# A change to a kernel

A Trainium2 kernel in raw Bass for eight cores. Each change is traced through the code before it is run; then its result is given, and at the end why.

## The inputs

From the reference program:

~~~python
kernel_name = 'mk_prb_d1_jaxref_1024_ba21f0'
def setup_inputs(seed: int = 0):
    np.random.seed(seed)
    _w = jnp.asarray
    def _L0_attn_setup():
        import jax, jax.numpy as jnp
        import numpy as np
        D_MODEL = 1024
        N_HEADS = 16
        HEAD_DIM = D_MODEL // N_HEADS
        ROPE_BASE = 10000.0
        def _rope_tables(T, dtype=jnp.float32):
            half = HEAD_DIM // 2
            inv_freq = 1.0 / ROPE_BASE ** (jnp.arange(0, HEAD_DIM, 2, dtype=jnp.float32) / HEAD_DIM)
            t = jnp.arange(T, dtype=jnp.float32)
            freqs = jnp.einsum('i,j->ij', t, inv_freq)
            return (jnp.cos(freqs).astype(dtype), jnp.sin(freqs).astype(dtype))
        def _apply_rotary(x, cos, sin):
            B, T, H, D = x.shape
            xr = x.reshape(B, T, H, D // 2, 2)
            x0, x1 = (xr[..., 0], xr[..., 1])
            c = cos[None, :, None, :]
            s = sin[None, :, None, :]
            out = jnp.stack([x0 * c - x1 * s, x0 * s + x1 * c], axis=-1)
            return out.reshape(B, T, H, D)
        key = jax.random.key(seed)
        ks = jax.random.split(key, 5)
        x = jax.random.normal(ks[0], (4, 1024, D_MODEL), dtype=jnp.float32)
        init = 1.0 / np.sqrt(D_MODEL)
        Wq = jax.random.uniform(ks[1], (D_MODEL, D_MODEL), jnp.float32, -init, init)
        Wk = jax.random.uniform(ks[2], (D_MODEL, D_MODEL), jnp.float32, -init, init)
        Wv = jax.random.uniform(ks[3], (D_MODEL, D_MODEL), jnp.float32, -init, init)
        Wo = jax.random.uniform(ks[4], (D_MODEL, D_MODEL), jnp.float32, -init, init)
        return {'x': x, 'Wq': Wq, 'Wk': Wk, 'Wv': Wv, 'Wo': Wo}
    _L0_attn_in = _L0_attn_setup()
    def _L0_ffn_setup():
        import jax, jax.numpy as jnp
        import numpy as np
        EMB_DIM = 1024
        HIDDEN = int(2 / 3 * 4 * EMB_DIM)
        NUM_EXPERTS = 8
        TOP_K = 2
        B, S = (4, 1024)
        key = jax.random.key(seed)
        ks = jax.random.split(key, 5)
        sc = 1.0 / np.sqrt(EMB_DIM)
        sh = 1.0 / np.sqrt(HIDDEN)
        return {'x': jax.random.normal(ks[0], (B, S, EMB_DIM), dtype=jnp.float32), 'Wg': jax.random.normal(ks[1], (NUM_EXPERTS, EMB_DIM), dtype=jnp.float32) * sc, 'W1': jax.random.normal(ks[2], (NUM_EXPERTS, HIDDEN, EMB_DIM), dtype=jnp.float32) * sc, 'W2': jax.random.normal(ks[3], (NUM_EXPERTS, HIDDEN, EMB_DIM), dtype=jnp.float32) * sc, 'W3': jax.random.normal(ks[4], (NUM_EXPERTS, EMB_DIM, HIDDEN), dtype=jnp.float32) * sh}
    _L0_ffn_in = _L0_ffn_setup()
    _d = {
        "L0_attn_x": _L0_attn_in["x"],
        "L0_attn_Wq": _L0_attn_in["Wq"],
        "L0_attn_Wk": _L0_attn_in["Wk"],
        "L0_attn_Wv": _L0_attn_in["Wv"],
        "L0_attn_Wo": _L0_attn_in["Wo"],
        "L0_ffn_Wg": _L0_ffn_in["Wg"],
        "L0_ffn_W1": _L0_ffn_in["W1"],
        "L0_ffn_W2": _L0_ffn_in["W2"],
        "L0_ffn_W3": _L0_ffn_in["W3"],
    }
    _x0 = _d["L0_attn_x"]
    _d["L0_attn_x"] = jax.random.normal(jax.random.fold_in(jax.random.key(seed), 1), (8, 2048, 1024), dtype=_x0.dtype)
    del _x0
    return _d
~~~

## The kernel

This version passes the check below. Parts that the changes do not touch are left out, as marked.

~~~python
import contextlib
import numpy as np
import concourse.bacc as bacc
import concourse.bass as bass
import concourse.mybir as mybir
from concourse.bass_utils import run_bass_kernel_spmd
F32 = mybir.dt.float32
BF16 = mybir.dt.bfloat16
I32 = mybir.dt.int32
AF = mybir.ActivationFunctionType
ALU = mybir.AluOpType
AX = mybir.AxisListType
T = 2048
D = 1024
KC = 8
NB = 16
NT = 4
NHP = 8
E = 8
HCH = 22
EPS = 1e-5
SCALE = 0.125
NBLK = 39
SLOTS = NBLK * 128
NPAIR = 20
NGRP = 5
HG = ((0, 6), (6, 12), (12, 17), (17, 22))
NQUAD = 10
NH = 8
NPT = 10
LAG = 2
A_XN = 0
A_QA = 32768
A_KA = 65536
A_V = 98304
A_AO = 131584
A_W = 164352
A_PT = 180736
A_C1 = 190976
A_TMP = 193536
A_KEEP = 211968
A_END = 212800
A_XW = 180736
A_RES = 188928
A_AOT = 197120
A_XG = 32768
# ... lines 47 to 49 left out
A_SCR = 202752
A_HQ = (194560, 129024, 200704)
A_CMB = 145408
def n_ch(q):
    return (q + 4) // 4
def groups_until(q, h):
    return sum(NH * n_ch(i) for i in range(q)) + h * n_ch(q)
def group_at(g):
    q = sum(groups_until(i, NH) <= g for i in range(NB))
    g -= groups_until(q, 0)
    return q, g // n_ch(q), g % n_ch(q)
def quad_blocks(q):
    return range(q * 4, min(q * 4 + 4, NBLK))
NPAIRS = HCH * NPAIR
NUNIT = 8 * NBLK
CH_HALF = sum(NH * n_ch(q) + 1 for q in range(NB))
GR_HALF = sum(NH * n_ch(q) for q in range(NB))
def build_nc():
# ... lines 68 to 70 left out
    wqk_l = dt("wqk_l", [2, 128, 8192], F32, kind="ExternalInput").ap()
# ... lines 72 to 86 left out
    mr_d = dt("mr_d", [2 * NB, NH, 256], BF16).ap()
    w3_b = dt("w3_b", [2, HCH, 128, 4096], BF16).ap()
    with contextlib.ExitStack() as ctx:
        en = ctx.enter_context
        base = (nc.sbuf_base + 31) // 32 * 32
        en(nc.sbuf_tensor("arena", [128, A_END], mybir.dt.uint8))
        def at(name, shape, dtype, off):
            return nc.alloc_sbuf_tensor_at(name, shape, dtype, offset=base + off)
# ... lines 95 to 109 left out
        qa = at("qa", [128, NH * T], BF16, A_QA)
        ka = at("ka", [128, NH * T], BF16, A_KA)
# ... lines 112 to 114 left out
        wqk = at("wqk", [128, 8192], BF16, A_W)
        wo = [at(f"wo{i}", [128, D], BF16, A_W + i * 2048) for i in range(NHP)]
        pt = [at(f"pt{i}", [128, 512], BF16, A_PT + i * 1024) for i in range(NPT)]
        tri = at("tri_s", [128, 256], BF16, A_C1)
        i128f = at("i128f", [128, 128], F32, A_C1 + 512)
        cmx = at("cmx", [128, 128], F32, A_C1 + 1024)
        nm = at("nm", [128, 32], F32, A_C1 + 1536)
        rinv = at("rinv", [128, 8], F32, A_C1 + 1664)
        mrow = at("mrow", [8, 256], BF16, A_C1 + 1728)
        i128b = at("i128b", [128, 128], BF16, A_KEEP)
# ... lines 125 to 146 left out
        pp = en(nc.psum_tensor("pp", [128, 4096], F32))
        def sem(n):
            return en(nc.semaphore(n))
        c_i128f, c_tri, c_wgr, c_rc = sem("c_i128f"), sem("c_tri"), sem("c_wgr"), sem("c_rc")
        c_ct, c_st, c_i128b = sem("c_ct"), sem("c_st"), sem("c_i128b")
        d_x = [sem(f"d_x{g}") for g in range(4)]
        d_wqk, d_wv = sem("d_wqk"), sem("d_wv")
        d_wo, d_zero, d_scat, d_xgT = sem("d_wo"), sem("d_zero"), sem("d_scat"), sem("d_xgT")
        d_mr, d_mw = sem("d_mr"), sem("d_mw")
        d_xw = (sem("d_xw0"), sem("d_xw1"))
        d_res = (sem("d_res0"), sem("d_res1"))
        d_w12 = (sem("d_w120"), sem("d_w121"))
# ... lines 159 to 169 left out
        g_zero, g_ones = sem("g_zero"), sem("g_ones")
# ... lines 171 to 175 left out
        p_qk, p_qt, p_v, p_s1, p_s2, p_pv = (sem("p_qk"), sem("p_qt"), sem("p_v"), sem("p_s1"),
                                             sem("p_s2"), sem("p_pv"))
        v_rps, v_rp, v_mx, v_nm, v_ao = sem("v_rps"), sem("v_rp"), sem("v_mx"), sem("v_nm"), sem("v_ao")
        a_qt, a_v, a_ex, a_aot = sem("a_qt"), sem("a_v"), sem("a_ex"), sem("a_aot")
# ... lines 180 to 184 left out
        qa_ht = qa[:].rearrange("p (h t) -> p h t", h=NH)
        ka_ht = ka[:].rearrange("p (h t) -> p h t", h=NH)
        va_bh = va[:].rearrange("p (b h c) -> p b h c", b=NB, h=16)
        ao_bh = ao[:].rearrange("p (b h c) -> p b h c", b=NB, h=16)
# ... lines 189 to 193 left out
        def _(e):
# ... lines 195 to 203 left out
            e.wait_ge(g_zero, 1)
            for j in range(NBLK):
                e.dma_start(xg[j * 128:(j + 1) * 128, :], zt[:]).then_inc(d_zero, 16)
            n_mx = 0
            for half in range(2):
                n_mx += NH * n_ch(0) + n_ch(1) + 1
                for qb in range(NB):
                    if qb > 0:
                        n_mx += (NH - 1) * n_ch(qb) + (n_ch(qb + 1) if qb + 1 < NB else 0) + 1
                    e.wait_ge(v_mx, n_mx)
                    e.dma_start(mr_d[half * NB + qb], mrow[:]).then_inc(d_mw, 16)
                    e.wait_ge(d_mw, 16 * (half * NB + qb + 1))
                    e.dma_start(qa_ht[64:66, :, qb * 128:(qb + 1) * 128],
                                mr_d[half * NB + qb].rearrange("h (r t) -> r h t", r=2)).then_inc(d_mr, 16)
            e.wait_ge(p_pv, 2 * GR_HALF)
            e.wait_ge(d_scat, 16 * 2 * NB)
            e.wait_ge(v_ao, 4 * NB)
            for b in range(2):
                e.dma_start(xw[b][:], x_in[b * 128:(b + 1) * 128, :]).then_inc(d_xw[b], 16)
# ... lines 223 to 244 left out
            e.wait_ge(p_h, NPAIRS)
            e.wait_ge(d_hst[0], 16 * HCH * NGRP // 2)
            e.wait_ge(d_hst[1], 16 * HCH * NGRP // 2)
            e.wait_ge(d_xgT, 16 * 8)
            n_quad = 0
            for h in range(2):
                for c0, c1 in HG:
                    for q in range(NQUAD):
                        w = len(quad_blocks(q)) * 128
                        ring = n_quad % 3
                        if n_quad >= 3:
                            po = n_quad - 3
                            e.wait_ge(p_y, (po // NQUAD) * NBLK + min((po % NQUAD) * 4 + 4, NBLK))
                        hv = hq[ring][:].rearrange("p (c t) -> p c t", c=6)
                        e.dma_start(hv[:, 0:c1 - c0, 0:w],
# ... lines 260 to 267 left out
        def _(e):
            e.memset(zt[:], 0.0).then_inc(g_zero, 1)
            e.dma_start(i128b[:], i128_in).then_inc(c_i128b, 16)
            e.dma_start(tri[:], tri_in).then_inc(c_tri, 16)
            for i in range(4):
                e.dma_start(wqk[:, i * 2048:(i + 1) * 2048],
                            wqk_l[0, :, i * 2048:(i + 1) * 2048]).then_inc(d_wqk, 16)
            e.wait_ge(v_xn, NB)
            e.wait_ge(a_xnr, NB)
            e.wait_ge(p_xt, NB)
            e.wait_ge(g_zero, 1)
            e.memset(ka[64:66, :], 1.0).then_inc(g_ones, 1)
            e.wait_ge(g_ones, 1)
            e.memset(va_bh[:, :, :, 64], 1.0).then_inc(g_ones, 1)
            e.wait_ge(v_rt, 1)
            e.wait_ge(d_zero, 16 * NBLK)
            for b in range(NB):
                for k in range(2):
                    e.indirect_dma_start(
                        xg[:, :], bass.IndirectOffsetOnAxis(ap=slots[:, k * NB + b:k * NB + b + 1], axis=0),
                        xnr[:, b * D:(b + 1) * D], None).then_inc(d_scat, 16)
            e.wait_ge(d_scat, 16 * 2 * NB)
            for i in range(4):
                e.dma_start(wv[:, i * 2048:(i + 1) * 2048],
                            wv_l[:, i * 2048:(i + 1) * 2048]).then_inc(d_wv, 16)
            e.wait_ge(p_qk, NB)
            for i in range(4):
                e.dma_start(wqk[:, i * 2048:(i + 1) * 2048],
                            wqk_l[1, :, i * 2048:(i + 1) * 2048]).then_inc(d_wqk, 16)
            for m in range(2 * HCH):
                h, c = m // HCH, m % HCH
                gh = sum(c >= c1 for _, c1 in HG)
                e.dma_start(w3_b[h, c], w3_l[h, c]).then_inc(d_cv[h * 4 + gh], 16)
            e.wait_ge(p_qk, 2 * NB)
            e.wait_ge(p_v, NB)
            for i in range(NHP):
                e.dma_start(wo[i][:], wo_r[i]).then_inc(d_wo, 16)
            for k in range(KC):
                e.dma_start(w12[0][k][:], w12_l[0, k]).then_inc(d_w12[0], 16)
            e.wait_ge(p_wo, 2 * NB)
            for c in range(1, HCH):
                if c >= 2:
                    e.wait_ge(p_h, NPAIR * (c - 1))
                for k in range(KC):
                    e.dma_start(w12[c % 2][k][:], w12_l[c, k]).then_inc(d_w12[c % 2], 16)
            e.wait_ge(d_y, 16 * NQUAD)
            e.wait_ge(a_ev, HCH * NGRP)
            for i in range(2):
                e.wait_ge(d_hst[i], 16 * HCH * NGRP // 2)
            for tb in range(NB):
                if tb >= 2:
                    e.wait_ge(d_out[tb % 2], 16 * (tb // 2))
                e.indirect_dma_start(ya[tb % 2][:], None, y_d[0][:, :], bass.IndirectOffsetOnAxis(
                    ap=slots[:, tb:tb + 1], axis=0)).then_inc(d_g[tb % 2], 16)
                e.indirect_dma_start(yb[tb % 2][:], None, y_d[0][:, :], bass.IndirectOffsetOnAxis(
                    ap=slots[:, NB + tb:NB + tb + 1], axis=0)).then_inc(d_g[tb % 2], 16)
            e.wait_ge(p_y, 7 * NBLK)
            e.wait_ge(d_y, 16 * 2 * NQUAD)
            for tb in range(NB):
                if tb >= 8:
                    e.wait_ge(d_out2[tb % 8], 16)
                e.indirect_dma_start(ya2[tb % 8][:], None, y_d[1][:, :], bass.IndirectOffsetOnAxis(
                    ap=slots[:, tb:tb + 1], axis=0)).then_inc(d_g2[tb % 8], 16)
                e.indirect_dma_start(yb2[tb % 8][:], None, y_d[1][:, :], bass.IndirectOffsetOnAxis(
                    ap=slots[:, NB + tb:NB + tb + 1], axis=0)).then_inc(d_g2[tb % 8], 16)
        @block.tensor
        def _(e):
            e.wait_ge(c_i128f, 16)
            e.wait_ge(c_wgr, 16)
            def gate(b):
                e.wait_ge(v_xnf, b + 1)
                for kc in range(KC):
                    r = e.matmul(pp[:, 3584 + b * 8:3592 + b * 8],
                                 xnf[b % 2][:, kc * 128:(kc + 1) * 128],
                                 wgr[:, kc * 8:(kc + 1) * 8], start=kc == 0, stop=kc == KC - 1)
                r.then_inc(p_gate, 1)
# ... lines 344 to 370 left out
            def head_transposes(half, b):
                m = half * NB + b
                e.wait_ge(v_rp, m + 1)
                if m > 0:
                    e.wait_ge(a_qt, m)
                for i in range(16):
                    tp = pp[:, (4 + i // 8) * 512:(5 + i // 8) * 512].bitcast(BF16)
                    r = e.transpose(tp[0:64, (i % 8) * 128:(i % 8 + 1) * 128],
                                    qkr[m % 2][:, i * 64:(i + 1) * 64], i128b[:])
                r.then_inc(p_qt, 1)
            def project_qk(half):
                e.wait_ge(d_wqk, 64 * (half + 1))
                for b in range(NB):
                    m = half * NB + b
                    if b >= 2:
                        e.wait_ge(v_rps, m - 1)
                    for n in range(2):
                        o = (m % 2) * 1024 + n * 512
                        for k in range(KC):
                            r = e.matmul(pp[:, o:o + 512],
                                         xn[:, k * T + b * 128:k * T + (b + 1) * 128],
                                         wqk[:, k * 1024 + n * 512:k * 1024 + (n + 1) * 512],
                                         start=k == 0, stop=k == KC - 1)
                    r.then_inc(p_qk, 1)
                    if b > 0:
                        head_transposes(half, b - 1)
                head_transposes(half, NB - 1)
# ... lines 398 to 411 left out
            for i in range(NBLK):
                e.reg_load(reg_e[i], tab[0:1, i:i + 1])
            n1 = 0
            n2 = 0
            npv = 0
            e.wait_ge(g_ones, 2)
            e.wait_ge(a_v, NB)
            def scores(q, h):
                nonlocal n1
                for c in range(n_ch(q)):
                    w = min(512, (q + 1) * 128 - c * 512)
                    last = c == n_ch(q) - 1
                    o = (n1 % 2) * 512
                    if n1 >= 2:
                        e.wait_ge(v_mx, n1 - 1)
                    r = e.matmul(pp[:, o:o + w], qa_ht[0:64, h, q * 128:(q + 1) * 128],
                                 ka_ht[0:64, h, c * 512:c * 512 + w], start=True, stop=not last)
                    if last:
                        r = e.matmul(pp[:, o + w - 128:o + w], i128b[:], tri[:, 0:128],
                                     start=False, stop=True)
                    r.then_inc(p_s1, 1)
                    n1 += 1
            def max_rows(half, q):
                nonlocal n1
                o = (n1 % 2) * 512
                e.wait_ge(v_nm, half * NB + q + 1)
                e.wait_ge(v_mx, n1 - 1)
                e.transpose(pp[0:8, o:o + 128], nm[:, (q % 4) * 8:(q % 4) * 8 + 8],
                            i128f[:]).then_inc(p_s1, 1)
                n1 += 1
            def weighted(half, g, q, h, c):
                nonlocal npv
                s = (half * NB + q) * 2 + h // 4
                if h % 4 == 0 and c == 0 and s >= 2:
                    e.wait_ge(v_ao, s - 1)
                e.wait_ge(a_ex, g + 1)
                o = (6 + s % 2) * 512 + (h % 4) * 65
                for kb in range(c * 4, min(c * 4 + 4, q + 1)):
                    r = e.matmul(pp[:, o:o + 65], pt[g % NPT][:, (kb - c * 4) * 128:(kb - c * 4 + 1) * 128],
                                 va_bh[:, kb, half * 8 + h, :], start=kb == 0, stop=kb == q)
                r.then_inc(p_pv, 1)
                npv += 1
            def turned(half, q, h):
                nonlocal n2
                for c in range(n_ch(q)):
                    o = (2 + n2 % 4) * 512
                    if n2 >= 4:
                        e.wait_ge(a_ex, n2 - 3)
                    for kb in range(c * 4, min(c * 4 + 4, q + 1)):
                        oo = o + (kb - c * 4) * 128
                        r = e.matmul(pp[:, oo:oo + 128], ka_ht[0:66, h, kb * 128:(kb + 1) * 128],
                                     qa_ht[0:66, h, q * 128:(q + 1) * 128], start=True, stop=kb != q)
                        if kb == q:
                            r = e.matmul(pp[:, oo:oo + 128], i128b[:], tri[:, 128:256],
                                         start=False, stop=True)
                    r.then_inc(p_s2, 1)
                    n2 += 1
                    lag = n2 - 1 - LAG
                    if lag >= half * GR_HALF:
                        weighted(half, lag, *group_at(lag - half * GR_HALF))
            for half in range(2):
                if half == 1:
                    e.wait_ge(v_mx, CH_HALF)
                    e.wait_ge(a_ex, GR_HALF)
                    project_qk(1)
                    e.wait_ge(v_rps, 2 * NB)
                e.wait_ge(a_qt, (half + 1) * NB)
                for h in range(NH):
                    scores(0, h)
                for h in range(NH):
                    scores(1, h)
                    if h == 0:
                        max_rows(half, 0)
                for q in range(NB):
                    e.wait_ge(d_mr, 16 * (half * NB + q + 1))
                    for h in range(NH):
                        if q + 2 < NB:
                            scores(q + 2, h)
                        if h == 0 and q + 1 < NB:
                            max_rows(half, q + 1)
                        turned(half, q, h)
                for g in range((half + 1) * GR_HALF - LAG, (half + 1) * GR_HALF):
                    weighted(half, g, *group_at(g - half * GR_HALF))
            e.wait_ge(d_wo, 16 * NHP)
            e.wait_ge(v_mx, 2 * CH_HALF)
            def rows_out(b):
                e.wait_ge(a_aot, b + 1)
                if b >= 2:
                    e.wait_ge(v_wo, 2 * (b - 1))
                for n in range(2):
                    o = (b % 2) * 1024 + n * 512
                    for hp in range(NHP):
                        r = e.matmul(pp[:, o:o + 512], aot[b % 2][:, hp * 128:(hp + 1) * 128],
                                     wo[hp][:, n * 512:(n + 1) * 512],
                                     start=hp == 0, stop=hp == NHP - 1)
                    r.then_inc(p_wo, 1)
            e.wait_ge(a_ex, 2 * GR_HALF)
            for b in range(NB):
                e.wait_ge(v_ao, 2 * NB + 2 * (b + 1))
                if b >= 2:
                    e.wait_ge(a_aot, b - 1)
                tp = pp[:, (4 + b % 2) * 512:(5 + b % 2) * 512].bitcast(BF16)
                for hp in range(NHP):
                    r = e.transpose(tp[:, hp * 128:(hp + 1) * 128],
                                    ao[:, b * D + hp * 128:b * D + (hp + 1) * 128], i128b[:])
                r.then_inc(p_aot, 1)
                if b > 0:
# ... lines 519 to 523 left out
            def transposes(n):
                c, pi = n // NPAIR, n % NPAIR
                g = n // 4
                if pi % 4 == 0 and g >= 2:
                    e.wait_ge(a_ev, g - 1)
                e.wait_ge(v_hid, n + 1)
                tp = pp[:, (4 + g % 2) * 512:(5 + g % 2) * 512].bitcast(BF16)
                for j in range(min(2, NBLK - pi * 2)):
                    o = (pi % 4) * 256 + j * 128
                    r = e.transpose(tp[:, o:o + 128], hid[n % 4][:, j * 128:(j + 1) * 128], i128b[:])
                r.then_inc(p_tp, 1)
# ... lines 535 to 555 left out
            transposes(NPAIRS - 1)
            e.wait_ge(a_ev, HCH * NGRP)
            e.wait_ge(v_hid, NPAIRS)
            for h in range(2):
# ... lines 560 to 582 left out
        def _(e):
            def rows(b):
                e.wait_ge(v_xn, b + 1)
                e.copy(xnr[:, b * D:(b + 1) * D], xt[b][:]).then_inc(a_xnr, 1)
            def cols(b):
                e.wait_ge(v_xnf, b + 1)
                e.copy(xn_kt[:, :, b * 128:(b + 1) * 128],
                       xnf[b % 2][:].rearrange("p (k t) -> p k t", k=KC)).then_inc(a_xn, 1)
# ... lines 591 to 604 left out
            def head_evicts(half, b):
                m = half * NB + b
                e.wait_ge(p_qt, m + 1)
                tq = pp[0:64, 2048:2560].bitcast(BF16).rearrange("p (h t) -> p h t", h=NH)
                tk = pp[0:64, 2560:3072].bitcast(BF16).rearrange("p (h t) -> p h t", h=NH)
                e.activation(qa_ht[0:64, :, b * 128:(b + 1) * 128], tq, AF.Copy, scale=SCALE)
                e.copy(ka_ht[0:64, :, b * 128:(b + 1) * 128], tk).then_inc(a_qt, 1)
            n2 = 0
            for half in range(2):
                if half == 1:
                    e.wait_ge(p_s2, GR_HALF)
                    e.wait_ge(p_s1, CH_HALF)
                for b in range(NB):
                    head_evicts(half, b)
# ... lines 619 to 621 left out
                        o = (b % 2) * 1024
                        e.copy(va_bh[:, b, :, 0:64],
                               pp[:, o:o + 1024].rearrange("p (h c) -> p h c", h=16)).then_inc(a_v, 1)
                for q in range(NB):
                    for h in range(NH):
                        for c in range(n_ch(q)):
                            w = min(512, (q + 1) * 128 - c * 512)
                            e.wait_ge(p_s2, n2 + 1)
                            if n2 >= NPT:
                                e.wait_ge(p_pv, n2 - NPT + 1)
                            o = (2 + n2 % 4) * 512
                            e.activation(pt[n2 % NPT][:, 0:w], pp[:, o:o + w], AF.Exp).then_inc(a_ex, 1)
                            n2 += 1
            for b in range(NB):
                e.wait_ge(p_aot, b + 1)
# ... lines 637 to 640 left out
            def evict(g):
                w = min(1024, SLOTS - (g % NGRP) * 1024)
                e.wait_ge(p_tp, g * 4 + 4)
                if g >= 2:
                    e.wait_ge(d_hst[g % 2], 16 * (g // 2))
                tp = pp[:, (4 + g % 2) * 512:(5 + g % 2) * 512].bitcast(BF16)
                e.copy(hst[g % 2][:, 0:w], tp[:, 0:w]).then_inc(a_ev, 1)
# ... lines 648 to 659 left out
            def store_y(h, q):
                blks = quad_blocks(q)
                e.wait_ge(v_y, (h * 4 + 3) * NBLK + blks[-1] + 1)
                e.dma_start(y_d[h][blks[0] * 128:(blks[-1] + 1) * 128, :]
                            .rearrange("(j p) n -> p j n", p=128),
                            yac_jn[:, blks[0]:blks[-1] + 1, :]).then_inc(d_y, 16)
            def load_w3(i):
                h, (c0, c1) = i // 4, HG[i % 4]
                e.wait_ge(d_cv[i], 16 * (c1 - c0))
                for cc in range(c0, c1):
                    e.dma_start(w3[i % 2][cc - c0][:], w3_b[h, cc]).then_inc(d_w3[i % 2], 16)
            e.wait_ge(p_h, NPAIRS)
            e.wait_ge(a_ev, HCH * NGRP)
            for i in range(2):
                e.wait_ge(d_hst[i], 16 * HCH * NGRP // 2)
            load_w3(1)
            for i in range(2, 5):
# ... lines 677 to 708 left out
        def _(e):
            n_step = 0
            def step(r):
                nonlocal n_step
                n_step += 1
                r.then_inc(v_step, 1)
                e.wait_ge(v_step, n_step)
            mv = lnst[:, 0:32].rearrange("p (b s) -> p b s", s=2)
            def stats(g):
                e.wait_ge(d_x[g], 16 * 4)
                for b in range(g * 4, g * 4 + 4):
                    e.bn_stats(bns[:, b * 12:b * 12 + 6], xt[b][:, 0:512])
                    r = e.bn_stats(bns[:, b * 12 + 6:b * 12 + 12], xt[b][:, 512:1024])
                step(r)
                for b in range(g * 4, g * 4 + 4):
                    r = e.bn_aggr(lnst[:, b * 2:b * 2 + 2], bns[:, b * 12:b * 12 + 12])
                step(r)
                e.tensor_scalar(lnst[:, 48 + g * 4:52 + g * 4], mv[:, g * 4:g * 4 + 4, 1], EPS, None,
                                ALU.add).then_inc(v_var, 1)
            def norm(g):
                e.wait_ge(a_sd, g + 1)
                step(e.reciprocal(lnst[:, 64 + g * 4:68 + g * 4], lnst[:, 32 + g * 4:36 + g * 4]))
                step(e.scalar_tensor_tensor(lnst[:, 80 + g * 4:84 + g * 4], mv[:, g * 4:g * 4 + 4, 0],
                                            -1.0, lnst[:, 64 + g * 4:68 + g * 4], ALU.mult, ALU.mult))
                for b in range(g * 4, g * 4 + 4):
                    e.tensor_scalar(xt[b][:], xt[b][:], lnst[:, 64 + b:65 + b], lnst[:, 80 + b:81 + b],
                                    ALU.mult, ALU.add).then_inc(v_xn, 1)
            def gather_cols(b):
                e.wait_ge(p_xt, b + 1)
                if b >= 2:
                    e.wait_ge(p_gate, b - 1)
                    e.wait_ge(a_xn, b - 1)
                o = (b % 2) * 1024
                e.tensor_copy(xnf[b % 2][:], pp[:, o:o + 1024]).then_inc(v_xnf, 1)
# ... lines 743 to 749 left out
            def be(i):
                return rt[i][:, 0:128].rearrange("p (b e) -> p b e", e=8)
            def cb(a):
                return a.unsqueeze(2).to_broadcast([128, NB, 8])
# ... lines 754 to 806 left out
            def rope(half):
                for b in range(NB):
                    m = half * NB + b
                    ps = pp[:, (m % 2) * 1024:(m % 2) * 1024 + 1024]
                    cs = cst[:, b * 32:(b + 1) * 32].unsqueeze(1).to_broadcast([128, 32, 32])
                    sn = snt[:, b * 64:(b + 1) * 64].rearrange("p (s f) -> p s f", s=2)
                    pg = ps.rearrange("p (g s f) -> p g s f", g=16, s=2)
                    tg = t2[:].rearrange("p (g s f) -> p g s f", g=16, s=2)
                    e.wait_ge(p_qk, m + 1)
                    e.tensor_tensor(t1[:].rearrange("p (g f) -> p g f", g=32),
                                    ps.rearrange("p (g f) -> p g f", g=32), cs, ALU.mult)
                    for s in range(2):
                        r = e.tensor_tensor(tg[:, :, s, :], pg[:, :, 1 - s, :],
                                            sn[:, s, :].unsqueeze(1).to_broadcast([128, 16, 32]), ALU.mult)
                    r.then_inc(v_rps, 1)
                    e.wait_ge(v_rps, m + 1)
                    if m >= 2:
                        e.wait_ge(p_qt, m - 1)
                    e.tensor_tensor(qkr[m % 2][:], t1[:], t2[:], ALU.add).then_inc(v_rp, 1)
                    e.wait_ge(v_rp, m + 1)
            n1 = 0
            cm_hc = cmx[:].rearrange("p (s h c) -> p s h c", s=4, h=NH)
            def maxima(q, h):
                nonlocal n1
                for c in range(n_ch(q)):
                    w = min(512, (q + 1) * 128 - c * 512)
                    o = (n1 % 2) * 512
                    e.wait_ge(p_s1, n1 + 1)
                    e.reduce_max(cm_hc[:, q % 4, h, c:c + 1], pp[:, o:o + w], axis=AX.X).then_inc(v_mx, 1)
                    n1 += 1
            def neg_max(q):
                e.wait_ge(v_mx, n1)
                e.reduce_max(nm[:, (q % 4) * 8:(q % 4) * 8 + 8], cm_hc[:, q % 4, :, 0:n_ch(q)],
                             axis=AX.X, negate=True).then_inc(v_nm, 1)
            def max_rows(half, q):
                nonlocal n1
                o = (n1 % 2) * 512
                e.wait_ge(p_s1, n1 + 1)
                if half * NB + q >= 1:
                    e.wait_ge(d_mw, 16 * (half * NB + q))
                step(e.tensor_copy(mrow[0:8, 0:128], pp[0:8, o:o + 128]))
                e.tensor_tensor(mrow[0:8, 128:256], pp[0:8, o:o + 128], mrow[0:8, 0:128],
                                ALU.subtract).then_inc(v_mx, 1)
                n1 += 1
            def attended(half, q, s):
                u = (half * NB + q) * 2 + s
                e.wait_ge(p_pv, half * GR_HALF + groups_until(q, s * 4 + 4))
                o = (6 + u % 2) * 512
                ps = pp[:, o:o + 260].rearrange("p (h c) -> p h c", h=4)
                step(e.reciprocal(rinv[:, 0:4], ps[:, :, 64]))
                e.tensor_tensor(ao_bh[:, q, half * 8 + s * 4:half * 8 + s * 4 + 4, :], ps[:, :, 0:64],
                                rinv[:, 0:4].unsqueeze(2).to_broadcast([128, 4, 64]),
                                ALU.mult).then_inc(v_ao, 1)
                e.wait_ge(v_ao, u + 1)
            for half in range(2):
                rope(half)
                for h in range(NH):
                    maxima(0, h)
                neg_max(0)
                for h in range(NH):
                    maxima(1, h)
                    if h == 0:
                        max_rows(half, 0)
                neg_max(1)
                for q in range(NB):
                    for h in range(NH):
                        if q + 2 < NB:
                            maxima(q + 2, h)
                        if h == 0 and q + 1 < NB:
                            max_rows(half, q + 1)
                        if h == 2 and q > 0:
                            attended(half, q - 1, 1)
                        if h == 6:
                            attended(half, q, 0)
                    if q + 2 < NB:
                        neg_max(q + 2)
                attended(half, NB - 1, 1)
            for b in range(NB):
                e.wait_ge(d_xw[b % 2], 16 * (b // 2 + 1))
# ... lines 886 to 903 left out
            def combine(tb):
                p = tb % 2
                e.wait_ge(d_rb[p], 16 * (tb // 2 + 1))
                e.wait_ge(d_g[p], 32 * (tb // 2 + 1))
                step(e.scalar_tensor_tensor(ya[p][:], ya[p][:], gts[:, tb:tb + 1], rb[p][:],
                                            ALU.mult, ALU.add))
                e.scalar_tensor_tensor(ya[p][:], yb[p][:], gts[:, 16 + tb:17 + tb], ya[p][:],
                                       ALU.mult, ALU.add).then_inc(v_cmb, 1)
# ... lines 912 to 938 left out
def _moving(w):
    return np.ascontiguousarray(w.T.reshape(8, 128, -1).transpose(1, 0, 2)).reshape(128, -1)
def _pairs_apart(w):
    return w.reshape(16, 32, 2, 1024).transpose(0, 2, 1, 3).reshape(1024, 1024)
def kernel(L0_attn_x, L0_attn_Wq, L0_attn_Wk, L0_attn_Wv, L0_attn_Wo,
# ... lines 944 to 954 left out
    wqk_l = np.stack([_moving(np.concatenate([Wqp[h * 512:(h + 1) * 512], Wkp[h * 512:(h + 1) * 512]]))
                      for h in range(2)])
# ... lines 957 to 959 left out
    HPAD = HCH * 128
# ... lines 961 to 983 left out
    tri = np.ascontiguousarray(np.concatenate([trineg, trineg.T], 1))
    rc = np.zeros((128, 560), np.float32)
    rc[:, 0:128] = np.tile(8.0 - np.arange(8), 16)[None, :]
    rc[:, 128:256] = np.tile(128.0 * np.arange(16), 8)[None, :]
# ... lines 988 to 1000 left out
~~~

## The check

Each version is built for the chip and then run in the instruction-level simulator with its race detector on. The run must end, and the outputs must be finite and agree with the reference within bounds. A version can fail by a data race, a semaphore race, a deadlock, NaN or inf, wrong values, a read of memory that it has not written, or a refusal by the build. The simulator fills memory that was never written with NaN and refuses most reads of bytes that still belong to an earlier tile.

## Change 1, to the kernel above

~~~diff
--- before.py
+++ after.py
@@ -29,6 +29,11 @@
 NH = 8
 NPT = 10
 LAG = 2
+ONES2 = float(np.array([0x3F803F80], np.uint32).view(np.float32)[0])
+AHEAD = 3
+ORDER = (1, 3, 6, 9, 12, 15, 14, 13, 11, 10, 8, 7, 5, 4, 2, 0)
+NC_EARLY = 12
+NC_HALF = (0, 0, 1, 1, 1, 2, 1, 2, 1, 1, 1, 1, 1, 1, 0, 0)
 A_XN = 0
 A_QA = 32768
 A_KA = 65536
@@ -50,14 +55,14 @@
 A_SCR = 202752
 A_HQ = (194560, 129024, 200704)
 A_CMB = 145408
-def n_ch(q):
-    return (q + 4) // 4
-def groups_until(q, h):
-    return sum(NH * n_ch(i) for i in range(q)) + h * n_ch(q)
+def n_ch(p):
+    return (ORDER[p] + 4) // 4 if p < NB else 0
+def groups_until(p, h):
+    return sum(NH * n_ch(i) for i in range(p)) + h * n_ch(p)
 def group_at(g):
-    q = sum(groups_until(i, NH) <= g for i in range(NB))
-    g -= groups_until(q, 0)
-    return q, g // n_ch(q), g % n_ch(q)
+    p = sum(groups_until(i, NH) <= g for i in range(NB))
+    g -= groups_until(p, 0)
+    return p, g // n_ch(p), g % n_ch(p)
 def quad_blocks(q):
     return range(q * 4, min(q * 4 + 4, NBLK))
 NPAIRS = HCH * NPAIR
@@ -152,7 +157,7 @@
         d_x = [sem(f"d_x{g}") for g in range(4)]
         d_wqk, d_wv = sem("d_wqk"), sem("d_wv")
         d_wo, d_zero, d_scat, d_xgT = sem("d_wo"), sem("d_zero"), sem("d_scat"), sem("d_xgT")
-        d_mr, d_mw = sem("d_mr"), sem("d_mw")
+        d_mr, d_mw, d_qz = (sem("d_mr0"), sem("d_mr1")), sem("d_mw"), sem("d_qz")
         d_xw = (sem("d_xw0"), sem("d_xw1"))
         d_res = (sem("d_res0"), sem("d_res1"))
         d_w12 = (sem("d_w120"), sem("d_w121"))
@@ -204,17 +209,19 @@
             e.wait_ge(g_zero, 1)
             for j in range(NBLK):
                 e.dma_start(xg[j * 128:(j + 1) * 128, :], zt[:]).then_inc(d_zero, 16)
-            n_mx = 0
             for half in range(2):
-                n_mx += NH * n_ch(0) + n_ch(1) + 1
-                for qb in range(NB):
-                    if qb > 0:
-                        n_mx += (NH - 1) * n_ch(qb) + (n_ch(qb + 1) if qb + 1 < NB else 0) + 1
-                    e.wait_ge(v_mx, n_mx)
-                    e.dma_start(mr_d[half * NB + qb], mrow[:]).then_inc(d_mw, 16)
-                    e.wait_ge(d_mw, 16 * (half * NB + qb + 1))
+                if half == 1:
+                    e.wait_ge(p_s2, GR_HALF)
+                    e.dma_start(qa[64:66, :], qa[66:68, :]).then_inc(d_qz, 16)
+                for p in range(NB):
+                    e.wait_ge(v_mx, half * CH_HALF + groups_until(p, NH) + n_ch(p + 1) + p + 1)
+                    e.dma_start(mr_d[half * NB + p], mrow[:]).then_inc(d_mw, 16)
+                    e.wait_ge(d_mw, 16 * (half * NB + p + 1))
+                    if half == 1 and p == 0:
+                        e.wait_ge(d_qz, 16)
+                    qb = ORDER[p]
                     e.dma_start(qa_ht[64:66, :, qb * 128:(qb + 1) * 128],
-                                mr_d[half * NB + qb].rearrange("h (r t) -> r h t", r=2)).then_inc(d_mr, 16)
+                                mr_d[half * NB + p].rearrange("h (r t) -> r h t", r=2)).then_inc(d_mr[p % 2], 16)
             e.wait_ge(p_pv, 2 * GR_HALF)
             e.wait_ge(d_scat, 16 * 2 * NB)
             e.wait_ge(v_ao, 4 * NB)
@@ -276,8 +283,10 @@
             e.wait_ge(a_xnr, NB)
             e.wait_ge(p_xt, NB)
             e.wait_ge(g_zero, 1)
-            e.memset(ka[64:66, :], 1.0).then_inc(g_ones, 1)
+            e.memset(qa[64:128, :].bitcast(F32), 0.0).then_inc(g_ones, 1)
             e.wait_ge(g_ones, 1)
+            e.memset(ka[64:128, :].bitcast(F32), ONES2).then_inc(g_ones, 1)
+            e.wait_ge(g_ones, 2)
             e.memset(va_bh[:, :, :, 64], 1.0).then_inc(g_ones, 1)
             e.wait_ge(v_rt, 1)
             e.wait_ge(d_zero, 16 * NBLK)
@@ -290,14 +299,32 @@
             for i in range(4):
                 e.dma_start(wv[:, i * 2048:(i + 1) * 2048],
                             wv_l[:, i * 2048:(i + 1) * 2048]).then_inc(d_wv, 16)
-            e.wait_ge(p_qk, NB)
-            for i in range(4):
-                e.dma_start(wqk[:, i * 2048:(i + 1) * 2048],
-                            wqk_l[1, :, i * 2048:(i + 1) * 2048]).then_inc(d_wqk, 16)
-            for m in range(2 * HCH):
+            def cast_w3(m):
                 h, c = m // HCH, m % HCH
                 gh = sum(c >= c1 for _, c1 in HG)
                 e.dma_start(w3_b[h, c], w3_l[h, c]).then_inc(d_cv[h * 4 + gh], 16)
+            m = 0
+            for half in range(2):
+                if half == 0:
+                    for _ in range(NC_EARLY):
+                        cast_w3(m)
+                        m += 1
+                    e.wait_ge(p_qk, NB)
+                    for i in range(4):
+                        e.dma_start(wqk[:, i * 2048:(i + 1) * 2048],
+                                    wqk_l[1, :, i * 2048:(i + 1) * 2048]).then_inc(d_wqk, 16)
+                else:
+                    e.wait_ge(p_s2, GR_HALF)
+                    for _ in range(2 * HCH - NC_EARLY - 2 * sum(NC_HALF)):
+                        cast_w3(m)
+                        m += 1
+                for p in range(NB):
+                    if NC_HALF[p] > 0:
+                        pm = min(p + 2, NB - 1)
+                        e.wait_ge(d_mr[pm % 2], 16 * (half * NB // 2 + pm // 2 + 1))
+                    for _ in range(NC_HALF[p]):
+                        cast_w3(m)
+                        m += 1
             e.wait_ge(p_qk, 2 * NB)
             e.wait_ge(p_v, NB)
             for i in range(NHP):
@@ -414,34 +441,35 @@
             n1 = 0
             n2 = 0
             npv = 0
-            e.wait_ge(g_ones, 2)
+            e.wait_ge(g_ones, 3)
             e.wait_ge(a_v, NB)
-            def scores(q, h):
+            def scores(p, h, c):
                 nonlocal n1
-                for c in range(n_ch(q)):
-                    w = min(512, (q + 1) * 128 - c * 512)
-                    last = c == n_ch(q) - 1
-                    o = (n1 % 2) * 512
-                    if n1 >= 2:
-                        e.wait_ge(v_mx, n1 - 1)
-                    r = e.matmul(pp[:, o:o + w], qa_ht[0:64, h, q * 128:(q + 1) * 128],
-                                 ka_ht[0:64, h, c * 512:c * 512 + w], start=True, stop=not last)
-                    if last:
-                        r = e.matmul(pp[:, o + w - 128:o + w], i128b[:], tri[:, 0:128],
-                                     start=False, stop=True)
-                    r.then_inc(p_s1, 1)
-                    n1 += 1
-            def max_rows(half, q):
+                q = ORDER[p]
+                w = min(512, (q + 1) * 128 - c * 512)
+                last = c == n_ch(p) - 1
+                o = (n1 % 3) * 512
+                if n1 >= 3:
+                    e.wait_ge(v_mx, n1 - 2)
+                r = e.matmul(pp[:, o:o + w], qa_ht[:, h, q * 128:(q + 1) * 128],
+                             ka_ht[:, h, c * 512:c * 512 + w], start=True, stop=not last)
+                if last:
+                    r = e.matmul(pp[:, o + w - 128:o + w], i128b[:], tri[:, 0:128],
+                                 start=False, stop=True)
+                r.then_inc(p_s1, 1)
+                n1 += 1
+            def max_rows(half, p):
                 nonlocal n1
-                o = (n1 % 2) * 512
-                e.wait_ge(v_nm, half * NB + q + 1)
-                e.wait_ge(v_mx, n1 - 1)
-                e.transpose(pp[0:8, o:o + 128], nm[:, (q % 4) * 8:(q % 4) * 8 + 8],
+                o = (n1 % 3) * 512
+                e.wait_ge(v_nm, half * NB + p + 1)
+                e.wait_ge(v_mx, n1 - 2)
+                e.transpose(pp[0:8, o:o + 128], nm[:, (p % 4) * 8:(p % 4) * 8 + 8],
                             i128f[:]).then_inc(p_s1, 1)
                 n1 += 1
-            def weighted(half, g, q, h, c):
+            def weighted(half, g, p, h, c):
                 nonlocal npv
-                s = (half * NB + q) * 2 + h // 4
+                q = ORDER[p]
+                s = (half * NB + p) * 2 + h // 4
                 if h % 4 == 0 and c == 0 and s >= 2:
                     e.wait_ge(v_ao, s - 1)
                 e.wait_ge(a_ex, g + 1)
@@ -451,45 +479,47 @@
                                  va_bh[:, kb, half * 8 + h, :], start=kb == 0, stop=kb == q)
                 r.then_inc(p_pv, 1)
                 npv += 1
-            def turned(half, q, h):
+            def turned(half, p, h, c):
                 nonlocal n2
-                for c in range(n_ch(q)):
-                    o = (2 + n2 % 4) * 512
-                    if n2 >= 4:
-                        e.wait_ge(a_ex, n2 - 3)
-                    for kb in range(c * 4, min(c * 4 + 4, q + 1)):
-                        oo = o + (kb - c * 4) * 128
-                        r = e.matmul(pp[:, oo:oo + 128], ka_ht[0:66, h, kb * 128:(kb + 1) * 128],
-                                     qa_ht[0:66, h, q * 128:(q + 1) * 128], start=True, stop=kb != q)
-                        if kb == q:
-                            r = e.matmul(pp[:, oo:oo + 128], i128b[:], tri[:, 128:256],
-                                         start=False, stop=True)
-                    r.then_inc(p_s2, 1)
-                    n2 += 1
-                    lag = n2 - 1 - LAG
-                    if lag >= half * GR_HALF:
-                        weighted(half, lag, *group_at(lag - half * GR_HALF))
+                q = ORDER[p]
+                o = (3 + n2 % 3) * 512
+                if n2 >= 3:
+                    e.wait_ge(a_ex, n2 - 2)
+                for kb in range(c * 4, min(c * 4 + 4, q + 1)):
+                    oo = o + (kb - c * 4) * 128
+                    r = e.matmul(pp[:, oo:oo + 128], ka_ht[:, h, kb * 128:(kb + 1) * 128],
+                                 qa_ht[:, h, q * 128:(q + 1) * 128], start=True, stop=kb != q)
+                    if kb == q:
+                        r = e.matmul(pp[:, oo:oo + 128], i128b[:], tri[:, 128:256],
+                                     start=False, stop=True)
+                r.then_inc(p_s2, 1)
+                n2 += 1
+                lag = n2 - 1 - LAG
+                if lag >= half * GR_HALF:
+                    weighted(half, lag, *group_at(lag - half * GR_HALF))
             for half in range(2):
                 if half == 1:
                     e.wait_ge(v_mx, CH_HALF)
                     e.wait_ge(a_ex, GR_HALF)
                     project_qk(1)
                     e.wait_ge(v_rps, 2 * NB)
+                    e.wait_ge(d_qz, 16)
                 e.wait_ge(a_qt, (half + 1) * NB)
-                for h in range(NH):
-                    scores(0, h)
-                for h in range(NH):
-                    scores(1, h)
-                    if h == 0:
-                        max_rows(half, 0)
-                for q in range(NB):
-                    e.wait_ge(d_mr, 16 * (half * NB + q + 1))
+                for i in range(-AHEAD, NB):
+                    p = i + AHEAD
+                    n_t = n_ch(i) if i >= 0 else 0
+                    if i >= 0:
+                        e.wait_ge(d_mr[i % 2], 16 * (half * NB // 2 + i // 2 + 1))
                     for h in range(NH):
-                        if q + 2 < NB:
-                            scores(q + 2, h)
-                        if h == 0 and q + 1 < NB:
-                            max_rows(half, q + 1)
-                        turned(half, q, h)
+                        if h == 0 and p == NB:
+                            max_rows(half, NB - 1)
+                        for c in range(max(n_ch(p), n_t)):
+                            if c < n_ch(p):
+                                scores(p, h, c)
+                                if h == 0 and p > 0 and c == n_ch(p) - 1:
+                                    max_rows(half, p - 1)
+                            if c < n_t:
+                                turned(half, i, h, c)
                 for g in range((half + 1) * GR_HALF - LAG, (half + 1) * GR_HALF):
                     weighted(half, g, *group_at(g - half * GR_HALF))
             e.wait_ge(d_wo, 16 * NHP)
@@ -507,7 +537,7 @@
                     r.then_inc(p_wo, 1)
             e.wait_ge(a_ex, 2 * GR_HALF)
             for b in range(NB):
-                e.wait_ge(v_ao, 2 * NB + 2 * (b + 1))
+                e.wait_ge(v_ao, 4 * NB)
                 if b >= 2:
                     e.wait_ge(a_aot, b - 1)
                 tp = pp[:, (4 + b % 2) * 512:(5 + b % 2) * 512].bitcast(BF16)
@@ -622,14 +652,14 @@
                         o = (b % 2) * 1024
                         e.copy(va_bh[:, b, :, 0:64],
                                pp[:, o:o + 1024].rearrange("p (h c) -> p h c", h=16)).then_inc(a_v, 1)
-                for q in range(NB):
+                for p in range(NB):
                     for h in range(NH):
-                        for c in range(n_ch(q)):
-                            w = min(512, (q + 1) * 128 - c * 512)
+                        for c in range(n_ch(p)):
+                            w = min(512, (ORDER[p] + 1) * 128 - c * 512)
                             e.wait_ge(p_s2, n2 + 1)
                             if n2 >= NPT:
                                 e.wait_ge(p_pv, n2 - NPT + 1)
-                            o = (2 + n2 % 4) * 512
+                            o = (3 + n2 % 3) * 512
                             e.activation(pt[n2 % NPT][:, 0:w], pp[:, o:o + w], AF.Exp).then_inc(a_ex, 1)
                             n2 += 1
             for b in range(NB):
@@ -826,60 +856,55 @@
                     e.wait_ge(v_rp, m + 1)
             n1 = 0
             cm_hc = cmx[:].rearrange("p (s h c) -> p s h c", s=4, h=NH)
-            def maxima(q, h):
+            def maxima(p, h):
                 nonlocal n1
-                for c in range(n_ch(q)):
-                    w = min(512, (q + 1) * 128 - c * 512)
-                    o = (n1 % 2) * 512
+                for c in range(n_ch(p)):
+                    w = min(512, (ORDER[p] + 1) * 128 - c * 512)
+                    o = (n1 % 3) * 512
                     e.wait_ge(p_s1, n1 + 1)
-                    e.reduce_max(cm_hc[:, q % 4, h, c:c + 1], pp[:, o:o + w], axis=AX.X).then_inc(v_mx, 1)
+                    e.reduce_max(cm_hc[:, p % 4, h, c:c + 1], pp[:, o:o + w], axis=AX.X).then_inc(v_mx, 1)
                     n1 += 1
-            def neg_max(q):
+            def neg_max(p):
                 e.wait_ge(v_mx, n1)
-                e.reduce_max(nm[:, (q % 4) * 8:(q % 4) * 8 + 8], cm_hc[:, q % 4, :, 0:n_ch(q)],
+                e.reduce_max(nm[:, (p % 4) * 8:(p % 4) * 8 + 8], cm_hc[:, p % 4, :, 0:n_ch(p)],
                              axis=AX.X, negate=True).then_inc(v_nm, 1)
-            def max_rows(half, q):
+            def max_rows(half, p):
                 nonlocal n1
-                o = (n1 % 2) * 512
+                o = (n1 % 3) * 512
                 e.wait_ge(p_s1, n1 + 1)
-                if half * NB + q >= 1:
-                    e.wait_ge(d_mw, 16 * (half * NB + q))
+                if half * NB + p >= 1:
+                    e.wait_ge(d_mw, 16 * (half * NB + p))
                 step(e.tensor_copy(mrow[0:8, 0:128], pp[0:8, o:o + 128]))
                 e.tensor_tensor(mrow[0:8, 128:256], pp[0:8, o:o + 128], mrow[0:8, 0:128],
                                 ALU.subtract).then_inc(v_mx, 1)
                 n1 += 1
-            def attended(half, q, s):
-                u = (half * NB + q) * 2 + s
-                e.wait_ge(p_pv, half * GR_HALF + groups_until(q, s * 4 + 4))
+            def attended(half, p, s):
+                u = (half * NB + p) * 2 + s
+                e.wait_ge(p_pv, half * GR_HALF + groups_until(p, s * 4 + 4))
                 o = (6 + u % 2) * 512
                 ps = pp[:, o:o + 260].rearrange("p (h c) -> p h c", h=4)
-                step(e.reciprocal(rinv[:, 0:4], ps[:, :, 64]))
-                e.tensor_tensor(ao_bh[:, q, half * 8 + s * 4:half * 8 + s * 4 + 4, :], ps[:, :, 0:64],
-                                rinv[:, 0:4].unsqueeze(2).to_broadcast([128, 4, 64]),
+                ri = rinv[:, (u % 2) * 4:(u % 2) * 4 + 4]
+                if u >= 2:
+                    e.wait_ge(v_ao, u - 1)
+                step(e.reciprocal(ri, ps[:, :, 64]))
+                e.tensor_tensor(ao_bh[:, ORDER[p], half * 8 + s * 4:half * 8 + s * 4 + 4, :], ps[:, :, 0:64],
+                                ri.unsqueeze(2).to_broadcast([128, 4, 64]),
                                 ALU.mult).then_inc(v_ao, 1)
-                e.wait_ge(v_ao, u + 1)
             for half in range(2):
                 rope(half)
-                for h in range(NH):
-                    maxima(0, h)
-                neg_max(0)
-                for h in range(NH):
-                    maxima(1, h)
-                    if h == 0:
-                        max_rows(half, 0)
-                neg_max(1)
-                for q in range(NB):
+                for i in range(-AHEAD, NB):
+                    p = i + AHEAD
                     for h in range(NH):
-                        if q + 2 < NB:
-                            maxima(q + 2, h)
-                        if h == 0 and q + 1 < NB:
-                            max_rows(half, q + 1)
-                        if h == 2 and q > 0:
-                            attended(half, q - 1, 1)
-                        if h == 6:
-                            attended(half, q, 0)
-                    if q + 2 < NB:
-                        neg_max(q + 2)
+                        if p < NB:
+                            maxima(p, h)
+                        if h == 0 and 0 < p <= NB:
+                            max_rows(half, p - 1)
+                        if h == 2 and i > 0:
+                            attended(half, i - 1, 1)
+                        if h == 6 and i >= 0:
+                            attended(half, i, 0)
+                    if p < NB:
+                        neg_max(p)
                 attended(half, NB - 1, 1)
             for b in range(NB):
                 e.wait_ge(d_xw[b % 2], 16 * (b // 2 + 1))
~~~

### Trace

1. The diff in its order.
 - Constants: `ONES2`, `AHEAD`, `ORDER`, `NC_EARLY` and `NC_HALF` are added; `n_ch` and `groups_until` now take a position `p`, and `group_at` returns one.
 - Semaphores: `d_mr` becomes a pair; `d_qz` is new.
 - Sync: row DMAs go by position, and a zeroing DMA of `qa[64:66]` precedes half 1.
 - GpSimd: memsets of `qa[64:128]` and `ka[64:128]`, and a new spread of the w3 casts.
 - PE: scores in banks 0-2, turned in 3-5, full 128-row operands, a three-block lead; the tail waits `v_ao` 64.
 - ACT: bank formula and width.
 - DVE: position indexing, two `rinv` slots, and the trailing `v_ao` wait dropped.

2. Counts. `ORDER` holds 0..15 once each. `n_ch` by position is 1,1,2,3,4,4,4,4,3,3,3,2,2,2,1,1, sum 40. So `GR_HALF` = 320 and `CH_HALF` = 336. `n_ch(16..18)` = 0 by the guard, so `ORDER` is never indexed past 15. `group_at` walks p, then h, then c, the order in which `turned` is called.

3. Sync's threshold: `half * CH_HALF + groups_until(p, NH) + n_ch(p + 1) + p + 1`. DVE does `maxima(p+1, 0)` and then `max_rows(p)`. For p=0: 8+1+0+1 = 10, and DVE has 8 maxima, 1 maximum and 1 row, so 10. For p=5: groups_until = 8·15 = 120, plus 4, plus 6 = 130; positions 0-5 give 120, `maxima(6,0)` 4, rows 6. For p=15: 320+0+16 = 336. Each threshold is the very increment of that row.

4. Do PE and DVE walk `n1` alike? PE emits `scores(p,0,*)` and, at the last c, `max_rows(p-1)`; DVE emits `maxima(p,0)` and then `max_rows(p-1)`. At p=16 both emit row 15 at h==0. Widths use `ORDER[p]` on both sides. They match.

5. PSUM slots. Score n1 writes bank n1%3 after `v_mx >= n1-2`, meaning entry n1-3 is read. The first `max_rows` has n1=9, so its wait of 7 covers entry 6, same bank. Turned n2 uses bank 3+n2%3 after `a_ex >= n2-2`, so exp n2-3 is finished; ACT uses the same formula. Weighted stays in banks 6 and 7. Bank 2 now takes scores: in half 0 `a_v` 16 precedes, in half 1 `v_rps` 32 does. Bank 3 is covered by the same waits, banks 4 and 5 by `a_qt`. Before `project_qk(1)`, `v_mx` 336 and `a_ex` 320 free banks 0-5. The `rows_out` calls follow `v_mx` 672 and `a_ex` 640. No pair of engines meets in a bank.

6. Can two DMAs fill one `d_mr` semaphore together? The Trainium skill's DMA page warns that in-flight DMAs sharing a semaphore can satisfy a wait early. DMA p and p+2 share. DMA p+2 needs `max_rows(p+2)`, which PE issues in iteration i=p, after `e.wait_ge(d_mr[i % 2], ...)` for p. The chain PE, `p_s1`, DVE, `v_mx`, sync orders them. First trip: DMA 2 comes after PE saw `d_mr[0]` at 16. Last: row 15 is issued at i=13 after d_mr of 13. Half 1's DMA 0 follows `p_s2` 320, hence every half-0 wait. The GpSimd waits, such as p=2, pm=4, `d_mr[0] >= 48`, name a definite DMA. Closed.

7. Rows 64-127. Scores now contract over 128 partitions. GpSimd zeroes qa 64-127 and fills ka 64-127 with 0x3F803F80, two bf16 ones. PE waits `g_ones` 3, so all bytes are written. In half 0 block q's rows 64:66 are zero during its scores, and its DMA comes only after `max_rows(p)`, after all scores of p. The DMA changes only that block's columns, which scores of other blocks do not read. In turned, rows 66-127 add 1·0. Values are preserved.

8. Half 1 needs those rows zero again. The zero DMA follows `p_s2` 320, when every turned of half 0 is finished; the old row DMAs had been waited on by PE. PE waits `d_qz` 16 before scores; sync waits it before the first new row write. ACT's evictions touch rows 0:64 only. Ordered both ways.

9. Who owned the qa bytes before the new memset? The declarations in lines 95-109 are left out. The memset stands after `v_xn` 16, `a_xnr` 16 and `p_xt` 16, which cover writer and readers of `xt`; sixteen 4096-byte tiles would equal the 65536 bytes of qa and ka. That placement is inferred, not printed. Some routing scratch there would be a hazard; nothing shown places it there.

10. Deadlock through `attended`. DVE at h==2 of i needs all groups of i-1. With LAG 2 the last is weighted after the second group of i: h=1 if n_ch(i)=1, else h=0, c=1. PE gets there before h=2. At h==6 DVE needs heads 0-3 of i, weighted no later than turned h=5. PE's `v_ao >= s-1` for head 4 of i needs `attended(i-1,1)`, already reachable. For i=1, p=4 (1 against 4 chunks): turned(1,1,0) releases group 7 of position 0 before `scores(4,2)`. For i=13 `max_rows(15)` needs `neg_max(15)`, ended in i=12. No cycle.

11. `rinv`: slot u%2 is rewritten after `v_ao >= u-1`, when the multiply of u-2 has finished. The slice of 4 stays within [128,8]. The reciprocal is followed by `step`, so the multiply reads fresh values. PE still waits `v_ao` before rewriting a bank. The tail's `v_ao` 64 suits the shuffled order, since b=0 is last.

12. `mrow` is rewritten after `d_mw` of the previous row. `cmx` and `nm` slots p%4: `neg_max(p-4)` was consumed by PE's transpose and that row's DVE read, both before maxima of p. RAW into `neg_max` is held by `v_mx, n1`.

13. Casts: 12 + 14 + (44-12-28 = 4) + 14 = 44, each m once, so `d_cv` totals hold. wv and the second wqk load are issued before any wait on the attention phase (the latter after `p_qk` 16). wo comes after waits that PE meets without wo. No cycle.

14. Accumulation: scores' tri matmul follows its own start in the same bank; turned columns finish one by one; a head's weighted chunks are consecutive in their bank, other matmuls falling in other banks. `first_mm` clearing a bank's bits, by the PSUM page, damages nothing unfinished.

15. Weighing. No fault was found. The riskiest new access is the full-height qa operand in half 1's scores, closed by `e.wait_ge(d_qz, 16)` in PE behind sync's `p_s2` wait. The residue is the unseen occupant of qa at the memset. The forecast is a pass.

Verdict before the run: it passes the check (chance of passing: 85 in 100).

### Result

The version passed the check. It also gave the right result on a Trainium2 chip.

## Why change 1 passed

A near version failed with a semaphore race:

~~~text
SemaphoreRace: PE (I-2773) waits for semaphore $117 d_mr >= 16, which can be met by SP (I-270) (incremented it to 16) and also by SP (I-274) (incremented it to 32): on hardware the wait may pass after either.
~~~

From that version to this one:

~~~diff
--- before.py
+++ after.py
@@ -158,5 +158,5 @@
         d_wqk, d_wv = sem("d_wqk"), sem("d_wv")
         d_wo, d_zero, d_scat, d_xgT = sem("d_wo"), sem("d_zero"), sem("d_scat"), sem("d_xgT")
-        d_mr, d_mw, d_qz = sem("d_mr"), sem("d_mw"), sem("d_qz")
+        d_mr, d_mw, d_qz = (sem("d_mr0"), sem("d_mr1")), sem("d_mw"), sem("d_qz")
         d_xw = (sem("d_xw0"), sem("d_xw1"))
         d_res = (sem("d_res0"), sem("d_res1"))
@@ -222,5 +222,5 @@
                     qb = ORDER[p]
                     e.dma_start(qa_ht[64:66, :, qb * 128:(qb + 1) * 128],
-                                mr_d[half * NB + p].rearrange("h (r t) -> r h t", r=2)).then_inc(d_mr, 16)
+                                mr_d[half * NB + p].rearrange("h (r t) -> r h t", r=2)).then_inc(d_mr[p % 2], 16)
             e.wait_ge(p_pv, 2 * GR_HALF)
             e.wait_ge(d_scat, 16 * 2 * NB)
@@ -321,5 +321,6 @@
                 for p in range(NB):
                     if NC_HALF[p] > 0:
-                        e.wait_ge(d_mr, 16 * (half * NB + min(p + 2, NB - 1) + 1))
+                        pm = min(p + 2, NB - 1)
+                        e.wait_ge(d_mr[pm % 2], 16 * (half * NB // 2 + pm // 2 + 1))
                     for _ in range(NC_HALF[p]):
                         cast_w3(m)
@@ -509,5 +510,5 @@
                     n_t = n_ch(i) if i >= 0 else 0
                     if i >= 0:
-                        e.wait_ge(d_mr, 16 * (half * NB + i + 1))
+                        e.wait_ge(d_mr[i % 2], 16 * (half * NB // 2 + i // 2 + 1))
                     for h in range(NH):
                         if h == 0 and p == NB:
~~~

The riskiest place is the row DMA's count. With `AHEAD = 3`, PE issues `max_rows(half, p - 1)`, row i+2, in iteration i. Row 0 therefore goes out at i=-2 and row 1 at i=-1, both before PE's wait for row 0 at i=0. Sync waits `d_mw` between rows but never `d_mr`, so the DMAs of rows 0 and 1 can be in flight together.

In the near version both raise one `d_mr`. The message reports that PE (I-2773), waiting for `d_mr >= 16`, can be met by SP (I-270) or SP (I-274). Only sync's row DMAs raise `d_mr`, in the order of the rows, so the increments to 16 and to 32 are those of rows 0 and 1. The message and the Trainium skill's DMA page agree: completions of two DMAs sharing a semaphore can fill a count early, which is why that page wants one semaphore per slot in flight.

`.then_inc(d_mr[p % 2], 16)` leaves only rows of one parity on a semaphore, so neighbours on it are rows p and p+2. Row i+2 comes after `e.wait_ge(d_mr[i % 2], ...)` for row i, so its DMA starts after that count is seen. GpSimd's waits use the same parity.

The kernel before change 1 kept one `d_mr` safely: it issued `max_rows(half, q + 1)` after the wait for q, so row q+1 could not overlap row q.

The trace in hindsight. The forecast was right. Step 6 decided it: it asked whether two DMAs can fill one `d_mr` and found that row p+2 starts only after PE's wait for row p, with the last case, row 15 at i=13, after the wait for 13. It did not say that rows p and p+1 can overlap, which is the reason the pair is needed.

Step 9 rested on left-out declarations and an inferred place for `xt`. The passing check and the right result on the chip settle that doubt for this version, as far as one run can.

To carry over. When a change lengthens the lead of a pipeline, recount how many DMAs on one semaphore can be in flight before the consumer's wait, and check that each DMA on that semaphore which the wait does not count is issued only after that wait or after the increments that it counts.
